# A change to a kernel

A Trainium2 kernel in raw Bass. Each change is traced through the code before it is run; then its result is given, and at the end why.

## The inputs

The reference program's inputs, by name, type and shape:

~~~text
L0_attn_x: float32 [8, 512, 128]
L0_attn_norm_w: float32 [128]
L0_attn_in_proj_w: float32 [772, 128]
L0_attn_conv_w: float32 [256, 1, 4]
L0_attn_conv_b: float32 [256]
L0_attn_A_log: float32 [4]
L0_attn_D: float32 [4]
L0_attn_dt_bias: float32 [4]
L0_attn_out_proj_w: float32 [128, 256]
L0_ffn_Wg: float32 [8, 128]
L0_ffn_W1: float32 [8, 512, 128]
L0_ffn_b1: float32 [8, 512]
L0_ffn_Wo: float32 [128, 256]
L0_ffn_bo: float32 [128]
L1_attn_ln_w: float32 [128]
L1_attn_ln_b: float32 [128]
L1_attn_Wh: float32 [128, 512]
L1_attn_bh: float32 [512]
L1_attn_Wqk: float32 [128, 128]
L1_attn_bqk: float32 [128]
L1_attn_qk_w: float32 [4, 128]
L1_attn_qk_b: float32 [4, 128]
L1_attn_rel_table: float32 [32]
L1_attn_Wout: float32 [256, 128]
L1_attn_bout: float32 [128]
L1_ffn_w_gate: int32 [384, 128]
L1_ffn_w_up: int32 [384, 128]
L1_ffn_w_down: int32 [128, 384]
~~~

## The kernel

This version passes the check below. Parts that the changes do not touch are left out, as marked.

~~~python
import concourse.bass as bass
from concourse import mybir
from contextlib import ExitStack
ALU = mybir.AluOpType
ACT = mybir.ActivationFunctionType
AX = mybir.AxisListType
F32 = mybir.dt.float32
F32R = mybir.dt.float32r
BF16 = mybir.dt.bfloat16
I32 = mybir.dt.int32
U32 = mybir.dt.uint32
P = 128
SEQS, TOK = 8, 512
CH = TOK // P
NT = SEQS * CH
HEADS, HD = 4, 64
INNER = HEADS * HD
EXPERTS, HID = 8, 256
GROUP = 32
FFN = 384
LN_EPS, RMS_EPS, TOP_EPS = 1e-5, 1e-6, 1e-9
FAR = -1e30
SPLIT = 4
GSEQS = (SPLIT, SEQS - SPLIT)
# ... lines 25 to 36 left out
BUCKETS = t5_buckets()
def build(nc, x_in, vectors, rows, in_wT, W1T, b1, squares, W4, b4, Wff, out):
    ctx = ExitStack()
    with ctx:
        def sb(name, shape, dt=F32):
            return ctx.enter_context(nc.sbuf_tensor(name, shape, dt))
        def sem(name):
            return ctx.enter_context(nc.semaphore(name))
# ... lines 45 to 49 left out
        def bank(b):
            return ps[:, b, :]
        ident = sb("ident", [P, P])
# ... lines 53 to 57 left out
        centre, avgrow, cumneg, allneg = squares4[:, 0], squares4[0:1, 1], squares4[:, 2], squares4[:, 3]
        lg, top = (squares4[:, 2 * k:2 * k + 2].rearrange("p a (s c e) -> p (a s) c e", s=SEQS // 2, c=CH) for k in range(2))
        far4 = sb("far4", [P, HEADS, P], BF16)
# ... lines 61 to 75 left out
        normw, convb, dskip, lnw, lnb = (columns[:, a:b] for a, b in ((0, 1), (9, 11), (11, 13), (13, 14), (14, 15)))
# ... lines 77 to 79 left out
        alog, dtb, table = shared[:, 0:4], shared[:, 4:8], shared[0:GROUP, 8:40]
        bo_rows, bout_rows = shared[:, 40:168], shared[:, 168:296]
        out_weights = sb("out_weights", [P, 6, P])
        w_out, w_o, w_att = (out_weights[:, 2 * k:2 * k + 2] for k in range(3))
        w4 = sb("w4", [P, 648])
        wg = w4[:, 640:648]
        w4s = sb("w4s", [P, 640])
        w4_hi = sb("w4_hi", [P, 640], F32R)
        w4_lo = sb("w4_lo", [P, 640], F32R)
        shifted = sb("shifted", [GROUP, 65])
        wffn = sb("wffn", [P, 3 * FFN])
        wffn_i = wffn[:].bitcast(I32)
        wff, wdn = wffn[:, 0:2 * FFN], wffn[:, 2 * FFN:].rearrange("p (m n) -> p m n", m=3)
        wff_hi = sb("wff_hi", [P, 2 * FFN], F32R)
        wff_lo = sb("wff_lo", [P, 2 * FFN], F32R)
        Zr = [sb(f"Z{k}", [P, CH, P]) for k in range(4)]
        Z = Zr[0]
        add = sb("add", [P, CH, P])
        z_cols, near, before = w_in[:, 0:TOK], w_in[:, TOK:TOK + P], w_in[:, TOK + P:TOK + 2 * P]
# ... lines 99 to 102 left out
        lndiff = sb("lndiff", [P, 1])
# ... lines 104 to 134 left out
        scratch = nc.dram_tensor("rel_scratch", [GROUP * 65], F32, kind="Internal").ap()
# ... lines 136 to 143 left out
        NC = NT * HEADS
        dt_t, ecum_t, etail_t, dec_t = (sb(n, [P, SEQS, CH, HEADS]) for n in ("dt_t", "ecum_t", "etail_t", "dec_t"))
        expA = sb("expA", [P, HEADS])
        parts = sb("parts", [P, NT, P], BF16)
# ... lines 148 to 154 stand in the diff
        lnb_avg = gz[1][:, 0, 0:P]
        Bf = sb("Bf", [P, TOK])
# ... lines 157 to 165 left out
        HALF = NC // 2
        sm = [tails[:, :, 0:HALF], Zr[3][:].rearrange("p c d -> p (c d)").rearrange("p (k n) -> p k n", k=8)]
        assert NC == P
# ... lines 169 to 172 left out
        Edec = sb("Edec", [P, 2, HEADS, P])
# ... lines 174 to 202 left out
        x_loaded, w1_loaded, weights_loaded, rel_written, rel_loaded = (
            sem(n) for n in ("x_loaded", "w1_loaded", "weights_loaded", "rel_written", "rel_loaded"))
        consts, fillers = sem("consts"), sem("fillers")
        set_v, set_t, set_a, set_g = sem("set_v"), sem("set_t"), sem("set_a"), sem("set_g")
        parts_written, rows_moved = ([sem(f"{n}{b}") for b in range(2)] for n in ("parts_written", "rows_moved"))
        out_stored = sem("out_stored")
        x_new, stats_made, mv_made, scale_made, z_made = (
            sem(n) for n in ("x_new", "stats_made", "mv_made", "scale_made", "z_made"))
        zT_made, hi_made, lo_made = sem("zT_made"), sem("hi_made"), sem("lo_made")
        zvar0_made, zpow0_made, cumexp_made = (sem(n) for n in ("zvar0_made", "zpow0_made", "cumexp_made"))
        resB_made, resB_tile, resC_made, rstats_made, rmv_made = (
# ... lines 214 to 220 stand in the diff
        xs_made, ladd_made, x_final = sem("xs_made"), sem("ladd_made"), sem("x_final")
        taps_made, conv2_made = sem("A_taps"), sem("A_conv2")
        early_loaded, resA_made = sem("early_loaded"), sem("resA_made")
        proj_made, tap_made, conv_made, bc_made, th_made, xc_made, tz_made, gz_made = (
            sem("A_" + n) for n in ("proj", "tap", "conv", "bc", "th", "xc", "tz", "gz"))
        G_made, T_made, D_made, E_made, M_made, dtx_made, btok_made, wdtx_made = (
            sem("A_" + n) for n in ("G", "T", "D", "E", "M", "dtx", "btok", "wdtx"))
        Y_made, y1_made, y_made, S_made, sd_made, st_made, YT_made, yf_made, yg_made, out_made = (
            sem("A_" + n) for n in ("Y", "y1", "y", "S", "sd", "st", "YT", "yf", "yg", "out"))
        logits_made, lg_read, gate_v, gate_a, pick_made, rank_made, rk_read, dest_made, z_cols_made, below_made, z_cols_T = (
            sem("G_" + n) for n in ("logits", "lg", "gate_v", "gate_a", "pick", "rank", "rk", "dest", "z_cols", "below", "z_cols_T"))
        table_v, table_made, back_made, cleared = sem("table_v"), sem("table_made"), sem("back_made"), [sem(f"cleared{g}") for g in range(2)]
        scattered = [sem(f"scattered{k}") for k in range(4)]
        slot_loaded = [sem(f"slot_loaded{k}") for k in range(AHEAD)]
        slot_stored = [sem(f"slot_stored{k}") for k in range(4)]
        zvar_made, zpow_made, rvar_made, rpow_made, ln_step = (
            sem(n) for n in ("zvar", "zpow", "rvar", "rpow", "ln_step"))
        slotT_made, slot_hi, slot_lo, h_made, tanh_made, g_made = (
            sem("S_" + n) for n in ("slotT", "hi", "lo", "h", "tanh", "g"))
        gathered = [sem(f"gathered{k}") for k in range(CH)]
        acc_made, accT_in_psum, accT_made, moe_made = (sem("B_" + n) for n in ("acc", "accTp", "accT", "moe"))
        cproj_made, cact_made, var_made, s1_made, s2_made, lkT_made, lkt_made, att_made = (
            sem("C_" + n) for n in ("proj", "act", "var", "s1", "s2", "lkT", "lkt", "att"))
        kv_made, kvs_made, o_made, og_made, cout_made, cz_made, czb_made = (
            sem("C_" + n) for n in ("kv", "kvs", "o", "og", "out", "cz", "czb"))
        gu_made, sg_made, hf_made, dn_made = (
            sem("D_" + n) for n in ("gu", "sg", "hf", "dn"))
# ... lines 248 to 250 left out
        NEARLY, NLOADS = 4, 4
# ... lines 252 to 306 left out
        def _(sp):
# ... lines 308 to 318 left out
            def next_w1(j):
                sp.wait_ge(w1_loaded, 16 * j)
# ... lines 321 to 327 stand in the diff
            next_w1(1)
            next_x(2)
            for dst, src in ((out_weights[:], squares.rearrange("k p n -> p k n")), (w4[:], W4), (b4r[:], b4),
                             (wffn_i, Wff)):
                sp.dma_start(dst, src).then_inc(weights_loaded, 16)
# ... lines 333 to 335 left out
            sp.wait_ge(fillers, 1)
            for b in range(2):
# ... lines 338 to 342 left out
                sp.dma_start(parts[0:3 * HEADS, b * NT // 2:(b + 1) * NT // 2, :],
                             parts_scratch[half].rearrange("(t r n) -> r t n", r=3 * HEADS, n=P)).then_inc(rows_moved[b], 16)
            sp.wait_ge(shifted_made, 2 + len(set(BUCKETS[16:])))
            sp.dma_start(scratch.rearrange("(p n) -> p n", n=65), shifted[:]).then_inc(rel_written, 16)
            sp.wait_ge(rel_written, 16)
            sp.wait_ge(fillers, 1)
            for g in range(P // GROUP):
                sp.dma_start(near[GROUP * g:GROUP * (g + 1), GROUP * g:GROUP * (g + 1)],
                             scratch[0:GROUP * 64].rearrange("(p n) -> p n", n=64)[:, 0:GROUP])\
                  .then_inc(rel_loaded, 16)
            for g in range(2):
                for first in range(0, GROWS[g], CLEAR):
                    sp.dma_start(z_rows[g][first:first + CLEAR, :].rearrange("(p r) d -> p r d", p=P),
                                 zero[:].unsqueeze(1).to_broadcast([P, CLEAR // P, P])).then_inc(cleared[g], 16)
# ... lines 357 to 373 left out
            def store_pair(g, j, many):
                r = ring(g, j)
                sp.wait_ge(g_made, GFIRST[g] + j + many)
                sp.dma_start(g_rows[g][j * P:(j + many) * P, :].rearrange("(k p) d -> p k d", p=P),
                             slot_g[:, r % 8:r % 8 + many]).then_inc(slot_stored[r // 2 % 4], 16)
# ... lines 379 to 394 left out
        def _(pool):
# ... lines 396 to 402 left out
            pool.affine_select(out=ident[:], in_=ident[:], compare_op=ALU.not_equal, fill=1.0, base=0,
                               pattern=[[-1, P]], channel_multiplier=1).then_inc(consts, 1)
            pool.affine_select(out=centre, in_=centre, compare_op=ALU.not_equal, fill=1.0 - 1.0 / P, base=0,
                               pattern=[[-1, P]], channel_multiplier=1).then_inc(set_g, 1)
            pool.affine_select(out=cumneg, in_=allneg, compare_op=ALU.is_ge, fill=0.0, base=0,
                               pattern=[[1, P]], channel_multiplier=-1).then_inc(consts, 1)
            pool.iota(tilei, pattern=[[1, 64]], base=0, channel_multiplier=0).then_inc(consts, 1)
            pool.wait_ge(consts, 3)
            pool.tensor_copy(tilef[:], tilei).then_inc(consts, 1)
            pool.tensor_copy(identb[:], ident[:]).then_inc(consts, 1)
            def power0(i):
                pool.wait_ge(zvar0_made, i + 1)
                if i > 1:
                    pool.wait_ge(xs_made, i - 1)
                    pool.wait_ge(z_made, (i - 1) * CH)
                pool.tensor_tensor(rstds0[:, i % 2], vars_t[:], mhalf[:], ALU.pow).then_inc(zpow0_made, 1)
# ... lines 419 to 448 left out
            def gate(step, place):
# ... lines 450 to 453 left out
                        power(1, i)
                if place == 1:
# ... lines 456 to 495 stand in the diff
            def decayedA(i, c):
                pool.wait_ge(dtx_made, i * CH + c + 1)
                pool.wait_ge(S_made, i * 3 + c)
                pool.tensor_tensor(wdtx[:].rearrange("p (h d) -> p h d", h=HEADS),
                                   dtx[:, c % 2].rearrange("p (h d) -> p h d", h=HEADS),
                                   etail_t[:, i, c, :].unsqueeze(2).to_broadcast([P, HEADS, HD]), ALU.mult)\
                    .then_inc(wdtx_made, 1)
            def convA(i, k):
                if k == 1:
                    pool.wait_ge(tap_made, i * 2 + 2)
                else:
                    pool.wait_ge(conv2_made, i * 3 + k - 1)
                pool.wait_ge(taps_made, i * 3 + k)
                pool.tensor_tensor(u[:, 1, k:], u[:, 1, k:], taps[k - 1][:, 0:TOK - k], ALU.add).then_inc(conv2_made, 1)
            def stepA(i, c, par, first=False, last=False):
                gate(i * CH + c, 0)
                if c + 1 < CH - 1:
                    decayedA(i, c + 1)
                    pool.wait_ge(st_made, i * 3 + c + 1)
                    pool.tensor_tensor(Sd.rearrange("p (h d) -> p h d", h=HEADS),
                                       St.rearrange("p (h d) -> p h d", h=HEADS),
                                       dec_t[:, i, c + 1, :].unsqueeze(2).to_broadcast([P, HEADS, HD]), ALU.mult)\
                        .then_inc(sd_made, 1)
                elif c == CH - 1 and not last:
                    decayedA(i + 1, 0)
                if c == 1 and not last:
                    convA(i + 1, 1)
                if not (first and c == 0):
                    gateA(i * CH + c - 1, (c + 3) % CH, par if c > 0 else 1 - par)
                if c == 1 and not last:
                    convA(i + 1, 2)
                    convA(i + 1, 3)
# ... lines 528 to 531 left out
            def stageA(i, par, first=False, last=False):
                for c in range(CH):
                    stepA(i, c, par, first, last)
            for k in range(1, 4):
# ... lines 536 to 548 stand in the diff
                gate(step, 0)
                gate(step, 1)
            for t in range(2 * CH + 3):
# ... lines 552 to 597 left out
        def _(act):
            def hi(stage, i, dst, free=None, value=0):
# ... lines 600 to 602 left out
                act.activation(dst, bank(5), ACT.Copy).then_inc(hi_made, 1)
            def z(stage, i, tiles=range(CH)):
# ... lines 605 to 623 left out
                for c in tiles:
                    act.activation(dst[:, c], X[:, i, c], ACT.Identity, bias=bias[:, c:c + 1],
                                   scale=rstd[:, c:c + 1]).then_inc(z_made, 1)
            def input_z(i, c, made):
                act.activation(z1[:, c], X[:, i, c], ACT.Identity, bias=x_shift[:, i, c:c + 1],
                               scale=x_rstd[:, i, c:c + 1]).then_inc(made, 1)
            def gate(step, place):
                for i, at in gate_at(step):
                    if place == 0 and at in (5, 6):
                        z(1, i, range(2 * at - 10, 2 * at - 8))
                    if place == 0 and at == 7:
                        act.wait_ge(z_cols_T, i + 1)
                        act.wait_ge(logits_made, i)
# ... lines 637 to 642 stand in the diff
            def w1_part(i):
                act.wait_ge(fold_made, i + 1)
                act.activation(w1_hi[:, i, :], bank(i % 2), ACT.Copy).then_inc(w1hi_made, 1)
            def dt_exp(b):
                act.wait_ge(step_v, 17 * b + 2)
                act.activation(sm[b][:, 1], sm[b][:, 0], ACT.Abs).then_inc(step_a, 1)
                act.wait_ge(step_a, 2 * b + 1)
                act.activation(sm[b][:, 2], sm[b][:, 1], ACT.Exp, scale=-1.0).then_inc(step_a, 1)
            def cum_exp(b):
                part = slice(b * SEQS // 2, (b + 1) * SEQS // 2)
                act.wait_ge(cum_copied, 2 * b + 2)
                for dst, src in ((ecum_t, sm[b][:, 3]), (etail_t, sm[b][:, 4]), (dec_t, bank(CUM_BANKS[b])[:, HALF:2 * HALF])):
                    act.activation(dst[:, part].rearrange("p s c h -> p (s c h)"), src, ACT.Exp).then_inc(cumexp_made, 1)
            def stage0(i):
                if i > 1:
                    act.wait_ge(dt_made, i - 1)
                hi(0, i, XT_hi[:, i, :])
                if i + 1 < SEQS:
# ... lines 661 to 672 stand in the diff
                act.wait_ge(xc_made, i * 2)
                act.activation(u[:, half], bank(half), ACT.Identity, bias=convb[:, half:half + 1],
                               scale=convw[:, half, 3:4]).then_inc(tap_made, 1)
                if half == 1:
                    act.wait_ge(conv2_made, i * 3)
                    for k in range(1, 4):
                        act.activation(taps[k - 1], bank(1), ACT.Identity,
                                       scale=convw[:, 1, 3 - k:4 - k]).then_inc(taps_made, 1)
# ... lines 681 to 687 stand in the diff
                    act.wait_ge(yf_made, free)
                act.activation(xc[par][:, half], u[:, half], ACT.Tanh).then_inc(th_made, 1)
            def bcA(i, n, par):
# ... lines 691 to 694 left out
                elif not isinstance(i, int) or i > 0:
                    act.wait_ge(Y_made, (i - 1) * CH)
                act.activation((Bf, Cf[par])[n][:], bank(n), ACT.Copy).then_inc(bc_made, 1)
            def tzA(i, half, par, free):
# ... lines 699 to 701 left out
                act.activation(gz[par][:, half], bank(half), ACT.Tanh, scale=0.5).then_inc(tz_made, 1)
            def decayA(i, c):
                if c < CH - 1:
# ... lines 705 to 707 left out
                    act.activation(Btok[:, (i * 3 + c) % 2], bank(3)[:, INNER:INNER + P], ACT.Copy).then_inc(btok_made, 1)
# ... lines 709 to 711 left out
            def stepA(i, c, par, first=False, last=False):
# ... lines 713 to 717 left out
                if c == 0:
# ... lines 719 to 721 left out
                    act.activation(ytok[:, 0], bank(6)[:, 0:INNER], ACT.Copy).then_inc(y_made, 1)
                    act.wait_ge(S_made, i * 3 + 1)
                    act.activation(St, bank(7)[:, 0:INNER], ACT.Copy).then_inc(st_made, 1)
# ... lines 725 to 737 left out
            def stageA(i, par, first=False, last=False):
                for c in range(CH):
                    stepA(i, c, par, first, last)
            for half in range(2):
                tanhA(0, half, 0, None)
            bcA(0, 0, 0)
# ... lines 744 to 754 stand in the diff
                act.wait_ge(slotT_made, n + 1)
                if n > 1:
                    act.wait_ge(h_made, quad_end(n - 2))
                act.activation(ZT_hi[n % 2][:], bank(4), ACT.Copy).then_inc(slot_hi, 1)
            def slot_tanh(n):
# ... lines 760 to 762 left out
                act.activation(half_tanh[:, n % 4], bank(H_BANKS[n % 4])[:, HID:2 * HID], ACT.Tanh, scale=0.5).then_inc(tanh_made, 1)
            def accT_copy(t, b):
# ... lines 765 to 767 left out
                act.activation(accT[:, t % 2], bank(b)[:, 0:HID].rearrange("p (k n) -> p k n", k=2), ACT.Copy)\
# ... lines 769 to 773 left out
            for n, (g, q) in enumerate(QUADS):
# ... lines 775 to 874 left out
        def _(dve):
            steps_ln = [0]
            def ln_op(ins):
                steps_ln[0] += 1
                ins.then_inc(ln_step, 1)
# ... lines 880 to 939 left out
            def lo(stage, i, dst, src):
# ... lines 941 to 1041 left out
            def slot_table(g, part):
                T, done = GTILES[g], g * 15
                seqs = slice(g * SPLIT, SPLIT + g * (SEQS - SPLIT))
                many = GSEQS[g] * 2 * CH
# ... lines 1046 to 1081 left out
                else:
# ... lines 1083 to 1085 left out
                    dve.reduce_sum(right[:, 0:many], moved, AX.X).then_inc(table_v, 1)
# ... lines 1087 to 1124 left out
            def w1lo(i):
                dve.wait_ge(w1hi_made, i + 1)
                dve.tensor_tensor(w1_lo[:, i, :], bank(i % 2), w1_hi[:, i, :].bitcast(F32), ALU.subtract).then_inc(w1lo_made, 1)
            cb = lambda a: a.unsqueeze(1).to_broadcast([P, NT // 2, HEADS])
            th3 = lambda a: a.rearrange("p (t h) -> p t h", h=HEADS)
            steps = [0]
            def step(ins):
                steps[0] += 1
                ins.then_inc(step_v, 1)
                dve.wait_ge(step_v, steps[0])
            def dt_in(b):
                dve.wait_ge(dt_made, (b + 1) * SEQS // 2)
# ... lines 1137 to 1159 stand in the diff
                dve.wait_ge(cum_in_psum, 2 * b + 2)
                dve.tensor_copy(m[:, 3], cum[:, 0:HALF]).then_inc(cum_copied, 1)
                dve.wait_ge(cum_copied, 2 * b + 1)
                dve.tensor_tensor(m[:, 4], cum[:, HALF:2 * HALF], m[:, 3], ALU.subtract).then_inc(cum_copied, 1)
                dve.tensor_copy(cparts[b][:, 0], m[:, 3]).then_inc(parts_made, 1)
                dve.wait_ge(parts_made, done + 1)
                dve.tensor_tensor(m[:, 5], m[:, 3], cparts[b][:, 0], ALU.subtract).then_inc(parts_made, 1)
                dve.wait_ge(parts_made, done + 2)
                dve.tensor_copy(cparts[b][:, 1], m[:, 5]).then_inc(parts_made, 1)
                dve.wait_ge(parts_made, done + 3)
                dve.tensor_tensor(m[:, 6], m[:, 5], cparts[b][:, 1], ALU.subtract).then_inc(parts_made, 1)
                dve.wait_ge(parts_made, done + 4)
                dve.tensor_copy(cparts[b][:, 2], m[:, 6]).then_inc(parts_made, 1)
# ... lines 1173 to 1194 stand in the diff
                        dve.wait_ge(x_loaded, (i + 4) * 8)
                    bn_stats(0, i + 2)
                if i + 1 < SEQS:
                    scales0(i + 1)
# ... lines 1199 to 1215 stand in the diff
            bn_stats(0, 0)
            vars0(0)
            dve.wait_ge(early_loaded, 16 * NEARLY)
            dve.tensor_scalar(w_in[:], w_in[:], normw[:], None, ALU.mult).then_inc(set_v, 1)
            scales0(0)
            bn_stats(0, 1)
# ... lines 1222 to 1231 stand in the diff
                else:
                    dve.wait_ge(conv_made, i * 3 + k - 1)
# ... lines 1234 to 1245 stand in the diff
            def heads(a):
                return a.rearrange("p (h d) -> p h d", h=HEADS)
            def byhead(a, i, c):
                return a[:, i, c, :].unsqueeze(2).to_broadcast([P, HEADS, HD])
# ... lines 1250 to 1257 left out
            def chunk_in(i, c):
# ... lines 1259 to 1265 left out
                dve.tensor_tensor(heads(dtx[:, c % 2]), heads(bank(3)[:, 0:INNER]), byhead(dt_t, i, c), ALU.mult)\
# ... lines 1267 to 1273 left out
            def residA(t, i, c):
                dve.wait_ge(out_made, t + 1)
                dve.wait_ge(YT_made, min(t + 2, NT))
# ... lines 1277 to 1286 left out
            def stepA(i, c, par, first=False, last=False):
# ... lines 1288 to 1311 left out
                if c == 0 and not last:
                    convA(i + 1, 1)
                if c == 1 and not last:
                    convA(i + 1, 2)
                    convA(i + 1, 3)
# ... lines 1317 to 1321 left out
                    gzA(i + 1, 1 - par, 1)
                gate(t, 2)
# ... lines 1324 to 1336 stand in the diff
            stageA(0, 0, first=True)
            for i in range(1, SEQS):
                stageA(i, i % 2, last=i == SEQS - 1)
            def slot_rest(n):
# ... lines 1341 to 1343 left out
                dve.tensor_tensor(ZT_lo[n % 2][:], bank(4), ZT_hi[n % 2][:].bitcast(F32), ALU.subtract).then_inc(slot_lo, 1)
# ... lines 1345 to 1522 left out
        def _(pe):
# ... lines 1524 to 1528 left out
            def keep_busy(many, b):
                for k in range(many):
                    pe.matmul(bank(b).rearrange("p (k n) -> p k n", k=4), identb[:],
                              identb[:].unsqueeze(1).to_broadcast([P, 4, P]), start=True, stop=True)
# ... lines 1533 to 1540 left out
            def gate(step, place):
                for i, at in gate_at(step):
                    if place == at - 7 and at in (8, 9):
                        if step < NT:
                            pe.wait_ge(yf_made, 2 * (step - 1))
                        else:
                            pe.wait_ge(resA_made, NT)
# ... lines 1548 to 1578 left out
                    if place == 0 and at == 7:
# ... lines 1580 to 1582 left out
                        for c in range(CH):
                            ins = pe.transpose(bank(7)[:, cols(c)], Zr[i % 4][:, c], ident[:])
                        ins.then_inc(z_cols_T, 1)
            def zt(par, c=None):
                part = slice(0, TOK) if c is None else cols(c)
                return ZT_hi[par][:, part], ZT_lo[par][:, part]
# ... lines 1589 to 1595 stand in the diff
            def parts_T(b):
                pe.wait_ge(parts_made, 6 * b + 5)
                for q in range(3):
# ... lines 1599 to 1615 stand in the diff
                    dst = bank(2 + i // 4)[:, 0:2 * HALF].rearrange("p (s c r) -> p s c r", s=SEQS // 2, c=CH)[:, i % 4, c]
                    zh, zl = XT_hi[:, i, cols(c)], XT_lo[:, i, cols(c)]
                    pe.matmul(dst[:, 0:2 * HEADS], zh, w_dt[:].rearrange("p k h -> p (k h)"), start=True, stop=False,
                              skip_group_check=True)
                    ins = pe.matmul(dst[:, 0:HEADS], zl, w_dt[:, 0], start=False, stop=True, skip_group_check=True)
                ins.then_inc(dt_made, 1)
# ... lines 1622 to 1628 stand in the diff
                    pe.matmul(dst, avgrow, b4r[:, part], start=False, stop=True)
                pe.matmul(bank(6)[:, P:P + EXPERTS], centre, wg[:], start=True, stop=True).then_inc(set_t, 1)
            PROJ = [256, 384, 512, 640, 0, 128]
            def projA(i, k):
                used = [(gz_made, i * 2 - 1), (gz_made, i * 2), (conv_made, i * 3 + 3), (taps_made, i * 3 + 3),
                        (bc_made, i * 2 + 1), (bc_made, i * 2 + 2)][k]
                if not (k < 2 and isinstance(i, int) and i == 0):
                    pe.wait_ge(*used)
                col = PROJ[k]
                split3(bank(k % 2), (w_in_hi[:, col:col + P], w_in_lo[:, col:col + P]),
                       (XT_hi[:, i, :], XT_lo[:, i, :])).then_inc(proj_made, 1)
            def chunk_in(i, c, par):
                t = i * CH + c
                if c == 0:
                    pe.wait_ge(xc_made, i * 2 + 2)
                    pe.wait_ge(bc_made, i * 2 + 1)
                    if i == 0:
                        pe.wait_ge(step_v, 17 + 2)
# ... lines 1647 to 1685 left out
            def stepA(i, c, par, first=False, last=False):
# ... lines 1687 to 1708 left out
                if not last:
                    for k in ((0,), (1,), (2, 3, 4), (5,))[c]:
                        projA(i + 1, k)
# ... lines 1712 to 1718 left out
                if not (first and c == 0):
                    yT_A(t - 1, (c + 3) % CH)
# ... lines 1721 to 1741 stand in the diff
                stageA(i, i % 2, last=i == SEQS - 1)
            def slot_T(n):
                g, q = QUADS[n]
                pe.wait_ge(slot_loaded[n % AHEAD], quad_loads(n))
                pe.wait_ge(slot_lo, n)
                if n == 0:
                    pe.wait_ge(E_made, NT)
                tiles = quad_tiles(g, q)
                for j in tiles:
                    ins = pe.transpose(bank(4)[:, cols(j % 4)], slot_z[n % AHEAD][:, j % 4], ident[:])
                ins.then_inc(slotT_made, 1)
            def slot_h(n, quad, j, expert):
                if n == 0:
                    pe.wait_ge(gz_made, 2 * SEQS)
                elif n == 2:
                    pe.wait_ge(dtx_made, NT)
                    pe.wait_ge(btok_made, 3 * SEQS)
                elif n == 3:
                    pe.wait_ge(M_made, NT)
                elif n > 3:
                    pe.wait_ge(g_made, n - 3)
                if j == 0:
                    pe.wait_ge(w1lo_made, SEQS)
# ... lines 1765 to 1775 left out
            def moe_out(t, b):
                pe.wait_ge(accT_made, t + 1)
                if t == 0:
                    pe.wait_ge(resA_made, NT)
# ... lines 1780 to 1996 left out
~~~

## The check

Each version is built for the chip and then run in the instruction-level simulator with its race detector on. The run must end, and the outputs must be finite and agree with the reference within bounds. A version can fail by a data race, a semaphore race, a deadlock, NaN or inf, wrong values, a read of memory that it has not written, or a refusal by the build. The simulator fills memory that was never written with NaN and refuses most reads of bytes that still belong to an earlier tile. The race detector takes semaphore waits and drains, with what follows from them, as order. Queue order serves between TensorE's matmuls and transposes, except in the row-tile case below; on another engine it does not order a compute instruction's write after an earlier compute instruction's read, whatever the distance. It also counts as data races, when nothing orders them, two engines on one PSUM bank and 32-partition quadrant, reads included; two matmuls from different row tiles of one tiling mode into one bank and quadrant; and two Pool instructions in which different Q7 cores both read or both write the same 16 partitions, the cores being counted from each operand's start partition. A wait on an engine's compute instruction covers its earlier compute instructions. Most reads of SBUF or PSUM bytes last written under another tensor's name are refused, padding included.

## Change 1, to the kernel above

~~~diff
--- before.py
+++ after.py
@@ -148,7 +148,9 @@
         headrows = sb("headrows", [P, HEADS, P], BF16)
         headrows_neg = sb("headrows_neg", [P, HEADS, P], BF16)
         work = sb("work", [P, 8, TOK])
-        b1r = work[0:1]
+        b1r, b1_avg = work[0:EXPERTS, 0], work[0:EXPERTS, 1]
+        b1_hi, b1_lo = (w[0:EXPERTS, 0:512] for w in (w4_hi, w4_lo))
+        one_hot = [w[0:EXPERTS, 0:512].rearrange("p (e n) -> p e n", n=P) for w in (wff_hi, wff_lo)]
         u = work[:, 0:2]
         xc = [work[:, 2:4], work[:, 4:6]]
         gz = [work[:, 6:8], sb("gz1", [P, 2, TOK])[:]]
@@ -214,7 +216,7 @@
             sem(n) for n in ("resB_made", "resB_tile", "resC_made", "rstats_made", "rmv_made"))
         fold_made, w1hi_made, w1lo_made, dt_made = (
             sem(n) for n in ("fold_made", "w1hi_made", "w1lo_made", "dt_made"))
-        step_v, step_a = sem("step_v"), sem("step_a")
+        step_v, step_a, step_p, bias_made, weights_made = (sem(n) for n in ("step_v", "step_a", "step_p", "bias_made", "weights_made"))
         expA_made, cum_in_psum, cum_copied, parts_made, partsT_in_psum, shifted_made, wlo_made, resD_made = (
             sem(n) for n in ("expA_made", "cum_in_psum", "cum_copied", "parts_made", "partsT_in_psum", "shifted_made",
                              "wlo_made", "resD_made"))
@@ -321,7 +323,7 @@
                 w1_pair(j)
             x_pair(0)
             for dst, src in ((columns[:], vectors), (w_in[:], in_wT), (shared[:], rows.to_broadcast([P, 296])),
-                             (b1r.rearrange("p e n -> p (e n)"), b1)):
+                             (b1r, b1.rearrange("o (e n) -> (o e) n", e=EXPERTS))):
                 sp.dma_start(dst, src).then_inc(early_loaded, 16)
             w1_pair(0)
             next_x(1)
@@ -456,40 +458,81 @@
                     for i, c in SCATTER_AT.get(step, ()):
                         scatter(i, c)
             power0(0)
+            pool.wait_ge(bias_made, 4)
+            pool.tensor_tensor(b1_lo, b1_avg, b1_hi.bitcast(F32), ALU.subtract).then_inc(bias_made, 1)
             pool.wait_ge(set_a, 2)
             pool.tensor_tensor(w_dt[:, 1], w_in[:, 768:772], w_dt[:, 0].bitcast(F32), ALU.subtract).then_inc(wlo_made, 1)
             pool.tensor_tensor(w_in_lo[:], w_in[:], w_in_hi[:].bitcast(F32), ALU.subtract).then_inc(wlo_made, 1)
-            for i in range(1, SEQS):
-                power0(i)
+            power0(1)
+            pool.memset(shifted[:], 0.0).then_inc(shifted_made, 1)
+            pool.wait_ge(early_loaded, 16 * NEARLY)
+            pool.wait_ge(shifted_made, 1)
+            root = float(P) ** 0.5
+            pool.tensor_scalar(shifted[:, 0:16], table[:, 0:16], root, None, ALU.mult).then_inc(shifted_made, 1)
+            for k in sorted(set(BUCKETS[16:])):
+                first, many = BUCKETS.index(k), BUCKETS.count(k)
+                pool.tensor_scalar(shifted[:, first:first + many], table[:, k:k + 1].to_broadcast([GROUP, many]),
+                                   root, None, ALU.mult).then_inc(shifted_made, 1)
+            power0(2)
             pool.tensor_copy(iota8[:], tilef[:, 0:EXPERTS]).then_inc(consts, 1)
             for g in range(2):
                 pool.tensor_scalar(regions[:, g], tilef[:, 0:EXPERTS], float(GCAP[g]), None, ALU.mult)\
                     .then_inc(consts, 1)
             pool.memset(counts[:], 0.0).then_inc(consts, 1)
+            power0(3)
             pool.memset(onesb[:], 1.0).then_inc(consts, 1)
             pool.memset(upto[:], 1.0).then_inc(consts, 1)
+            pool.memset(parts[:].bitcast(F32), 0.0).then_inc(set_g, 1)
+            pool.memset(near, FAR).then_inc(fillers, 1)
+            power0(4)
+            pool.memset(headrows[:], 1.0).then_inc(set_g, 1)
+            pool.memset(far4[:], 0.0).then_inc(set_g, 1)
+            pool.memset(before, 1.0 / GROUP).then_inc(fillers, 1)
+            power0(5)
+            pool.wait_ge(set_g, 10)
+            pool.affine_select(out=headrows[:], in_=headrows[:], compare_op=ALU.is_ge, fill=0.0, base=0,
+                               pattern=[[-3, HEADS], [0, P]], channel_multiplier=1).then_inc(set_g, 1)
+            power0(6)
+            pool.affine_select(out=far4[:], in_=far4[:], compare_op=ALU.is_ge, fill=FAR, base=0,
+                               pattern=[[0, HEADS], [1, P]], channel_multiplier=-1).then_inc(set_g, 1)
+            power0(7)
+            pool.wait_ge(set_g, 12)
+            pool.affine_select(out=headrows[:], in_=headrows[:], compare_op=ALU.is_ge, fill=0.0, base=2,
+                               pattern=[[3, HEADS], [0, P]], channel_multiplier=-1).then_inc(set_g, 1)
+            pool.wait_ge(set_g, 13)
+            pool.tensor_scalar(headrows_neg[:], headrows[:], -1.0, None, ALU.mult).then_inc(set_g, 1)
+            steps_p = [0]
+            def step(ins):
+                steps_p[0] += 1
+                ins.then_inc(step_p, 1)
+                pool.wait_ge(step_p, steps_p[0])
+            def late_dt():
+                m = sm[1]
+                dt = dt_t[:, SEQS // 2:].rearrange("p s c h -> p (s c h)")
+                pool.wait_ge(step_v, 21)
+                step(pool.tensor_tensor(m[:, 7], m[:, 2], m[:, 6], ALU.mult))
+                step(pool.tensor_tensor(m[:, 5], m[:, 7], m[:, 7], ALU.mult))
+                step(pool.tensor_scalar(m[:, 6], m[:, 5], 1.0 / 15, 1.0 / 13, ALU.mult, ALU.add))
+                for k in (11, 9, 7, 5, 3):
+                    step(pool.tensor_tensor(m[:, 6], m[:, 6], m[:, 5], ALU.mult))
+                    step(pool.tensor_scalar(m[:, 6], m[:, 6], 1.0 / k, None, ALU.add))
+                step(pool.tensor_tensor(m[:, 6], m[:, 6], m[:, 5], ALU.mult))
+                step(pool.tensor_scalar(m[:, 6], m[:, 6], 1.0, 2.0, ALU.add, ALU.mult))
+                step(pool.tensor_tensor(m[:, 6], m[:, 6], m[:, 7], ALU.mult))
+                step(pool.tensor_scalar(m[:, 1], m[:, 0], 0.0, None, ALU.max))
+                step(pool.tensor_tensor(dt, m[:, 6], m[:, 1], ALU.add))
+                step(pool.tensor_tensor(m[:, 7].rearrange("p (t h) -> p t h", h=HEADS),
+                                        dt.rearrange("p (t h) -> p t h", h=HEADS),
+                                        expA[:].unsqueeze(1).to_broadcast([P, NT // 2, HEADS]), ALU.mult))
+                assert steps_p[0] == 19
+            late_dt()
             pool.wait_ge(consts, 11)
             pool.affine_select(out=upto[:], in_=upto[:], compare_op=ALU.is_ge, fill=0.0, base=0,
                                pattern=[[1, EXPERTS], [-1, EXPERTS]], channel_multiplier=0).then_inc(consts, 1)
             pool.affine_select(out=earlier[:], in_=onesb[:], compare_op=ALU.is_ge, fill=0.0, base=-1,
                                pattern=[[1, P]], channel_multiplier=-1).then_inc(consts, 1)
-            pool.memset(parts[:].bitcast(F32), 0.0).then_inc(set_g, 1)
-            pool.memset(headrows[:], 1.0).then_inc(set_g, 1)
-            pool.memset(far4[:], 0.0).then_inc(set_g, 1)
-            pool.wait_ge(set_g, 10)
-            pool.affine_select(out=headrows[:], in_=headrows[:], compare_op=ALU.is_ge, fill=0.0, base=0,
-                               pattern=[[-3, HEADS], [0, P]], channel_multiplier=1).then_inc(set_g, 1)
-            pool.affine_select(out=far4[:], in_=far4[:], compare_op=ALU.is_ge, fill=FAR, base=0,
-                               pattern=[[0, HEADS], [1, P]], channel_multiplier=-1).then_inc(set_g, 1)
-            pool.wait_ge(set_g, 12)
-            pool.affine_select(out=headrows[:], in_=headrows[:], compare_op=ALU.is_ge, fill=0.0, base=2,
-                               pattern=[[3, HEADS], [0, P]], channel_multiplier=-1).then_inc(set_g, 1)
-            pool.wait_ge(set_g, 13)
-            pool.tensor_scalar(headrows_neg[:], headrows[:], -1.0, None, ALU.mult).then_inc(set_g, 1)
             pool.wait_ge(set_g, 14)
-            pool.memset(near, FAR).then_inc(fillers, 1)
-            pool.memset(before, 1.0 / GROUP).then_inc(fillers, 1)
-            pool.wait_ge(fillers, 2)
+            pool.wait_ge(consts, 13)
             for g in range(P // GROUP):
                 pool.memset(before[GROUP * g:GROUP * (g + 1), 0:GROUP * (g + 1)], 0.0).then_inc(fillers, 1)
             pool.wait_ge(fillers, 2 + P // GROUP)
@@ -536,13 +579,14 @@
                 convA(0, k)
             decayedA(0, 0)
             stageA(0, 0, first=True)
-            for n, (lo, w, hi) in enumerate(((wff_lo, wff, wff_hi), (w4_lo, w4s, w4_hi))):
-                pool.wait_ge(set_a, n + 3)
-                pool.tensor_tensor(lo[:], w[:], hi[:].bitcast(F32), ALU.subtract).then_inc(wlo_made, 1)
             pool.wait_ge(rel_loaded, 16 * (P // GROUP))
             pool.affine_select(out=near, in_=near, compare_op=ALU.is_ge, fill=FAR, base=0,
                                pattern=[[1, P]], channel_multiplier=-1).then_inc(fillers, 1)
-            for i in range(1, SEQS):
+            stageA(1, 1)
+            for n, (lo, w, hi) in enumerate(((w4_lo, w4s, w4_hi), (wff_lo, wff, wff_hi))):
+                pool.wait_ge(set_a, n + 3)
+                pool.tensor_tensor(lo[:], w[:], hi[:].bitcast(F32), ALU.subtract).then_inc(wlo_made, 1)
+            for i in range(2, SEQS):
                 stageA(i, i % 2, last=i == SEQS - 1)
             gateA(NT - 1, CH - 1, 1)
             for step in range(NT, GATE_END):
@@ -637,6 +681,13 @@
                         act.activation(z_cols, bank(7), ACT.Copy).then_inc(z_cols_made, 1)
             act.wait_ge(early_loaded, 16 * NEARLY)
             act.activation(expA[:], alog[:], ACT.Exp).then_inc(expA_made, 1)
+            act.wait_ge(consts, 1)
+            for k in range(2):
+                act.activation(one_hot[k], ident[0:EXPERTS, 4 * k:4 * k + 4].unsqueeze(2).to_broadcast([EXPERTS, 4, P]), ACT.Copy)\
+                   .then_inc(bias_made, 1)
+            act.activation(b1_avg, b1r, ACT.Copy, scale=1.0 / P).then_inc(bias_made, 1)
+            act.wait_ge(bias_made, 3)
+            act.activation(b1_hi, b1_avg, ACT.Copy).then_inc(bias_made, 1)
             act.wait_ge(set_v, 1)
             act.activation(w_in_hi[:], w_in[:], ACT.Copy).then_inc(set_a, 1)
             act.activation(w_dt[:, 0], w_in[:, 768:772], ACT.Copy).then_inc(set_a, 1)
@@ -661,12 +712,11 @@
                     z(0, i + 1)
                 if i == 4:
                     dt_exp(0)
-                if i == 6:
-                    cum_exp(0)
                 w1_part(i)
             z(0, 0)
             for i in range(SEQS):
                 stage0(i)
+            cum_exp(0)
             dt_exp(1)
             def tapA(i, half):
                 act.wait_ge(proj_made, i * 6 + half + 1)
@@ -681,7 +731,6 @@
             act.wait_ge(set_v, 3)
             for half in range(2):
                 tapA(0, half)
-            cum_exp(1)
             def tanhA(i, half, par, free):
                 act.wait_ge((conv_made, conv2_made)[half], i * 3 + 3)
                 if free is not None:
@@ -744,11 +793,16 @@
             bcA(0, 1, 0)
             tzA(0, 0, 0, None)
             tzA(0, 1, 0, None)
+            cum_exp(1)
             decayA(0, 0)
-            for n, (h, w) in enumerate(((wff_hi, wff), (w4_hi, w4s))):
-                act.wait_ge(set_v, (7, 9)[n])
-                act.activation(h[:], w[:], ACT.Copy).then_inc(set_a, 1)
+            act.wait_ge(weights_loaded, 16 * NLOADS)
+            act.activation(out_weights[:, 0:4], out_weights[:, 0:4], ACT.Copy, scale=0.5).then_inc(weights_made, 1)
             stageA(0, 0, first=True)
+            act.activation(wffn[:], wffn_i, ACT.Copy).then_inc(weights_made, 1)
+            act.wait_ge(set_v, 6)
+            act.activation(w4_hi[:], w4s[:], ACT.Copy).then_inc(set_a, 1)
+            act.wait_ge(weights_made, 2)
+            act.activation(wff_hi[:], wff, ACT.Copy).then_inc(set_a, 1)
             for i in range(1, SEQS):
                 stageA(i, i % 2, last=i == SEQS - 1)
             def slot_halves(n):
@@ -1137,23 +1191,26 @@
                 raw = bank(2 + b)[:, 0:2 * HALF].rearrange("p (t k h) -> p t k h", k=2, h=HEADS)
                 step(dve.tensor_tensor(th3(sm[b][:, 0]), raw[:, :, 0], cb(dtb[:]), ALU.add))
                 step(dve.tensor_tensor(th3(sm[b][:, 0]), th3(sm[b][:, 0]), raw[:, :, 1], ALU.add))
-            def dt_steps(b):
-                m = sm[b]
-                dt = dt_t[:, b * SEQS // 2:(b + 1) * SEQS // 2].rearrange("p s c h -> p (s c h)")
-                dve.wait_ge(step_a, 2 * b + 2)
-                step(dve.tensor_scalar(m[:, 5], m[:, 2], 2.0, None, ALU.add))
-                step(dve.reciprocal(m[:, 6], m[:, 5]))
-                step(dve.tensor_tensor(m[:, 7], m[:, 2], m[:, 6], ALU.mult))
-                step(dve.tensor_tensor(m[:, 5], m[:, 7], m[:, 7], ALU.mult))
-                step(dve.tensor_scalar(m[:, 6], m[:, 5], 1.0 / 15, None, ALU.mult))
-                for k in (13, 11, 9, 7, 5, 3):
-                    step(dve.scalar_tensor_tensor(m[:, 6], m[:, 6], 1.0 / k, m[:, 5], ALU.add, ALU.mult))
-                step(dve.scalar_tensor_tensor(m[:, 6], m[:, 6], 1.0, m[:, 7], ALU.add, ALU.mult))
-                step(dve.tensor_scalar(m[:, 1], m[:, 0], 0.0, None, ALU.max))
-                step(dve.scalar_tensor_tensor(dt, m[:, 6], 2.0, m[:, 1], ALU.mult, ALU.add))
-                dve.wait_ge(expA_made, 1)
-                step(dve.tensor_tensor(th3(m[:, 7]), th3(dt), cb(expA[:]), ALU.mult))
-                assert steps[0] == 17 * (b + 1)
+            def dt_steps(part):
+                m = sm[0]
+                dt = dt_t[:, 0:SEQS // 2].rearrange("p s c h -> p (s c h)")
+                if part == 0:
+                    dve.wait_ge(step_a, 2)
+                    step(dve.tensor_scalar(m[:, 5], m[:, 2], 2.0, None, ALU.add))
+                    step(dve.reciprocal(m[:, 6], m[:, 5]))
+                    step(dve.tensor_tensor(m[:, 7], m[:, 2], m[:, 6], ALU.mult))
+                    step(dve.tensor_tensor(m[:, 5], m[:, 7], m[:, 7], ALU.mult))
+                elif part == 1:
+                    step(dve.tensor_scalar(m[:, 6], m[:, 5], 1.0 / 15, None, ALU.mult))
+                    for k in (13, 11, 9, 7, 5, 3):
+                        step(dve.scalar_tensor_tensor(m[:, 6], m[:, 6], 1.0 / k, m[:, 5], ALU.add, ALU.mult))
+                else:
+                    step(dve.scalar_tensor_tensor(m[:, 6], m[:, 6], 1.0, m[:, 7], ALU.add, ALU.mult))
+                    step(dve.tensor_scalar(m[:, 1], m[:, 0], 0.0, None, ALU.max))
+                    step(dve.scalar_tensor_tensor(dt, m[:, 6], 2.0, m[:, 1], ALU.mult, ALU.add))
+                    dve.wait_ge(expA_made, 1)
+                    step(dve.tensor_tensor(th3(m[:, 7]), th3(dt), cb(expA[:]), ALU.mult))
+                    assert steps[0] == 17
             def cum_parts(b):
                 m, cum = sm[b], bank(CUM_BANKS[b])
                 done = 6 * b
@@ -1173,22 +1230,6 @@
             def parts_rows(b):
                 dve.wait_ge(partsT_in_psum, b + 1)
                 dve.tensor_copy(cpartsT[b], partsT_bank(b).rearrange("p (q n) -> p q n", q=3)).then_inc(parts_made, 1)
-            def other_weights():
-                dve.wait_ge(weights_loaded, 16 * NLOADS)
-                dve.tensor_scalar(out_weights[:, 0:4], out_weights[:, 0:4], 0.5, None, ALU.mult).then_inc(set_v, 1)
-                dve.tensor_scalar(w4s[:], w4[:, 0:640], lnw[:], None, ALU.mult).then_inc(set_v, 1)
-                ln_op(dve.tensor_tensor(lndiff[:], lnw[:], lnb[:], ALU.subtract))
-                dve.wait_ge(ln_step, steps_ln[0])
-                dve.tensor_scalar(lnb_avg, allneg, lndiff[:], 1.0 / P, ALU.mult, ALU.mult).then_inc(set_v, 1)
-                dve.memset(shifted[:], 0.0).then_inc(shifted_made, 1)
-                dve.wait_ge(shifted_made, 1)
-                root = float(P) ** 0.5
-                dve.tensor_scalar(shifted[:, 0:16], table[:, 0:16], root, None, ALU.mult).then_inc(shifted_made, 1)
-                for k in sorted(set(BUCKETS[16:])):
-                    first, many = BUCKETS.index(k), BUCKETS.count(k)
-                    dve.tensor_scalar(shifted[:, first:first + many], table[:, k:k + 1].to_broadcast([GROUP, many]),
-                                      root, None, ALU.mult).then_inc(shifted_made, 1)
-                dve.tensor_copy(wffn[:], wffn_i).then_inc(set_v, 1)
             def stage0(i):
                 if i + 2 < SEQS:
                     if i % 2 == 0:
@@ -1199,17 +1240,17 @@
                 if i + 2 < SEQS:
                     vars0(i + 2)
                 if i == 6:
+                    ln_op(dve.tensor_tensor(lndiff[:], lnw[:], lnb[:], ALU.subtract))
+                    dve.wait_ge(ln_step, steps_ln[0])
+                    dve.tensor_scalar(lnb_avg, allneg, lndiff[:], 1.0 / P, ALU.mult, ALU.mult).then_inc(set_v, 1)
+                if i == 6:
                     dve.tensor_scalar(convw[:], convw[:], 0.5, None, ALU.mult).then_inc(set_v, 1)
                     dve.tensor_scalar(convb[:], convb[:], 0.5, None, ALU.mult).then_inc(set_v, 1)
                 lo(0, i, XT_lo[:, i, :], XT_hi[:, i, :])
                 if i == 4:
                     dt_in(0)
-                if i == 5:
-                    dt_steps(0)
-                if i == 6:
-                    cum_parts(0)
-                if i == 7:
-                    parts_rows(0)
+                if i > 4:
+                    dt_steps(i - 5)
                 if i > 0:
                     w1lo(i - 1)
             dve.wait_ge(x_loaded, 16)
@@ -1222,10 +1263,9 @@
             vars0(1)
             for i in range(SEQS):
                 stage0(i)
+            w1lo(SEQS - 1)
+            cum_parts(0)
             dt_in(1)
-            w1lo(SEQS - 1)
-            dt_steps(1)
-            other_weights()
             def convA(i, k):
                 if k == 1:
                     dve.wait_ge(tap_made, i * 2 + 1)
@@ -1234,12 +1274,17 @@
                 dve.scalar_tensor_tensor(u[:, 0, k:], bank(0)[:, 0:TOK - k], convw[:, 0, 3 - k:4 - k],
                                          u[:, 0, k:], ALU.mult, ALU.add).then_inc(conv_made, 1)
             convA(0, 1)
-            cum_parts(1)
+            dve.wait_ge(step_a, 4)
+            step(dve.tensor_scalar(sm[1][:, 5], sm[1][:, 2], 2.0, None, ALU.add))
+            step(dve.reciprocal(sm[1][:, 6], sm[1][:, 5]))
             convA(0, 2)
+            convA(0, 3)
+            parts_rows(0)
             def add_biases():
                 dve.wait_ge(set_t, 1)
-                dve.tensor_tensor(w4s[:, 0:512], w4s[:, 0:512], bank(7), ALU.add).then_inc(set_v, 1)
-                dve.tensor_tensor(w4s[:, 512:640], w4s[:, 512:640], bank(6)[:, 0:P], ALU.add).then_inc(set_v, 1)
+                dve.scalar_tensor_tensor(w4s[:, 0:512], w4[:, 0:512], lnw[:], bank(7), ALU.mult, ALU.add).then_inc(set_v, 1)
+                dve.scalar_tensor_tensor(w4s[:, 512:640], w4[:, 512:640], lnw[:], bank(6)[:, 0:P], ALU.mult, ALU.add)\
+                   .then_inc(set_v, 1)
                 dve.tensor_copy(wg[:], bank(6)[:, P:P + EXPERTS]).then_inc(set_v, 1)
                 dve.wait_ge(consts, 4)
                 dve.tensor_scalar(tilerow[:], tilef[0:1], float(P * P), None, ALU.mult).then_inc(set_v, 1)
@@ -1324,13 +1369,13 @@
             def stageA(i, par, first=False, last=False):
                 for c in range(CH):
                     stepA(i, c, par, first, last)
-            convA(0, 3)
             xcA(0, 0, 0)
             xcA(0, 0, 1)
-            parts_rows(1)
-            add_biases()
             gzA(0, 0, 0)
             gzA(0, 0, 1)
+            add_biases()
+            cum_parts(1)
+            parts_rows(1)
             chunk_in(0, 0)
             decayed(0, 0)
             dve.wait_ge(consts, 13)
@@ -1589,7 +1634,7 @@
             pe.wait_ge(consts, 5)
             keep_busy(22, 6)
             def dt_cum(b):
-                pe.wait_ge(step_v, 17 * (b + 1))
+                pe.wait_ge(*((step_v, 17), (step_p, 19))[b])
                 cum = bank(CUM_BANKS[b])
                 pe.matmul(cum[:, 0:HALF], cumneg, sm[b][:, 7], start=True, stop=True).then_inc(cum_in_psum, 1)
                 pe.matmul(cum[:, HALF:2 * HALF], allneg, sm[b][:, 7], start=True, stop=True).then_inc(cum_in_psum, 1)
@@ -1599,17 +1644,18 @@
                     ins = pe.transpose(partsT_bank(b)[:, q * P:(q + 1) * P], cparts[b][:, q], identb[:])
                 ins.then_inc(partsT_in_psum, 1)
             def stage0(i):
+                if i > 0:
+                    keep_busy(2, 6)
                 zT(0, i)
                 pe.wait_ge(w1_loaded, (i // 2 + 1) * 16)
                 pe.wait_ge(early_loaded, 16 * NEARLY)
                 if i > 1:
                     pe.wait_ge(w1lo_made, i - 1)
                 pe.matmul(bank(i % 2), centre, w1[:, i, :], start=True, stop=False)
-                pe.matmul(bank(i % 2), avgrow, b1r[:, i, :], start=False, stop=True).then_inc(fold_made, 1)
-                if i == 6:
-                    dt_cum(0)
-                if i == 7:
-                    parts_T(0)
+                pe.wait_ge(bias_made, 5)
+                pe.matmul(bank(i % 2), one_hot[i // 4][:, i % 4], b1_hi, start=False, stop=False)
+                pe.matmul(bank(i % 2), one_hot[i // 4][:, i % 4], b1_lo, start=False, stop=True).then_inc(fold_made, 1)
+                keep_busy(1 if i > 0 else 0, 6)
                 pe.wait_ge(lo_made, i + 1)
                 pe.wait_ge(wlo_made, 2)
                 for c in range(CH):
@@ -1622,7 +1668,8 @@
             for i in range(SEQS):
                 stage0(i)
             def bias_products():
-                pe.wait_ge(set_v, 6)
+                pe.wait_ge(set_v, 4)
+                pe.wait_ge(weights_loaded, 16 * NLOADS)
                 pe.wait_ge(parts_made, 6)
                 for dst, part in ((bank(7), slice(0, 512)), (bank(6)[:, 0:P], slice(512, 640))):
                     pe.matmul(dst, lnb_avg, w4[:, part], start=True, stop=False)
@@ -1721,21 +1768,27 @@
             def stageA(i, par, first=False, last=False):
                 for c in range(CH):
                     stepA(i, c, par, first, last)
+            pe.wait_ge(w1lo_made, SEQS - 1)
+            projA(0, 0)
             pe.wait_ge(w1lo_made, SEQS)
-            projA(0, 0)
             projA(0, 1)
-            dt_cum(1)
-            for k in range(2, 6):
+            dt_cum(0)
+            for k in range(2, 4):
+                projA(0, k)
+            parts_T(0)
+            for k in range(4, 6):
                 projA(0, k)
             pe.wait_ge(lo_made, SEQS)
             pairsA(0, 0)
+            bias_products()
+            dt_cum(1)
             pe.wait_ge(cumexp_made, 6)
             parts_T(1)
-            bias_products()
             pe.wait_ge(rows_moved[0], 16)
             pe.wait_ge(fillers, 1)
             chunk_in(0, 0, 0)
-            pe.wait_ge(set_v, 10)
+            pe.wait_ge(set_v, 8)
+            pe.wait_ge(weights_made, 1)
             pe.wait_ge(consts, 13)
             stageA(0, 0, first=True)
             for i in range(1, SEQS):
~~~

### Trace

1. The hunks, in order.
 - Views: `b1r` becomes `work[0:8, 0]`, `b1_avg` becomes `work[0:8, 1]`. `b1_hi`/`b1_lo` lie in `w4_hi`/`w4_lo`, `one_hot` in `wff_hi`/`wff_lo`.
 - Semaphores: `step_p`, `bias_made`, `weights_made` are new.
 - SP: `b1` loads as [8, 512].
 - Pool: `b1_lo`, `shifted`, interleaved memsets and selects, `late_dt`, later `*_lo` halves in a new order.
 - Act: bias pieces, `cum_exp` moves, scaling of `out_weights`, `wffn` conversion, later hi halves.
 - DVE: `dt_steps` in three parts, `other_weights` gone, `lnb_avg` at i == 6, fused `add_biases`, moved `cum_parts`/`parts_rows`.
 - PE: one-hot bias matmuls, `keep_busy` on bank 6, moved `dt_cum`, `parts_T`, `bias_products`, new counts.

2. Fold values. `one_hot[k][e, j, :]` copies `ident[e, 4k+j]`, so `one_hot[i // 4][:, i % 4]` is 1 only on row e = i. For i = 0, 5, 7 it selects rows 0, 5, 7. The product is `b1[i]/128` on every partition, in hi and lo parts. The removed line used `avgrow` for the same averaged bias. The operands are [8,128] and [8,512], one bank of output, written as float32r by Act or Pool under the names `w4_hi`, `w4_lo`, `wff_hi`, `wff_lo`.

3. Order of the bias pieces. `bias_made` goes 1, 2 (one-hots), 3 (`b1_avg`), 4 (`b1_hi`), all on Act; Pool waits 4 and adds 5; PE waits 5. `ident` is behind `consts` 1, the first Pool increment there. Act waits `bias_made` 3 before rereading `b1_avg`. No foreign increment can meet an earlier wait. `u = work[:, 0:2]` is overwritten by `tapA` after `proj_made`, hence after PE's wait for 5.

4. New counts of `set_v`: `w_in` 1, `lnb_avg` 2, `convw` 3, `convb` 4, `w4s` 5 and 6, `wg` 7, `tilerow` 8. Act still has `act.wait_ge(set_v, 3)` before `tapA(0, half)`, which reads `convb`. Is `convb` raced? `tapA` also waits `proj_made` 1; PE issues that after `pe.wait_ge(w1lo_made, SEQS - 1)`. The stale 3 is harmless.

5. Other `set_v` waits. PE waits 4 for `lnb_avg` and separately `weights_loaded` 64 for `w4`, `b4r`, `wg`. Act waits 6 for all of `w4s`. PE waits 8, past `wg`. The fused adds read `w4` behind `set_t`, which follows PE's load wait, and take one PSUM input each. Hidden waits on `set_v` are not visible.

6. `near` and `before` are columns 512..767 of `w_in`. The memset of `near` now comes soon after `w_in_lo` reads them on Pool, and queue order gives no write-after-read there. In between stands `pool.wait_ge(shifted_made, 1)`, on a Pool memset issued after `w_in_lo`, so the read is covered. Act's reads are covered by `set_a` 2.

7. `fillers` 1 used to follow `set_g` 14; it now precedes `headrows`, `headrows_neg` and `far4`. PE has only `pe.wait_ge(fillers, 1)` before `chunk_in`. Does PE meet unfinished rows? Its earlier `dt_cum(1)` waits `step_p` 19, and `late_dt` is issued after `headrows_neg`. Covered. SP's write into `parts` needs only the `parts` memset, issued before `near`. The removed `fillers` 2 wait is replaced by `set_g` 14, whose instruction follows the `before` memset.

8. Constants. After `parts`, `headrows`, `far4` the count `set_g` is 10 as before, then 11, 12, 13, 14 with waits 12 and 13. `consts` still reaches 11, then 13. `shifted_made` is 1, 2, then one per bucket, matching SP's `2 + len(...)`. All Pool operands of these start at partition 0.

9. `step_v`: `dt_in(0)` 2, the three parts 4+7+4 give 17, `dt_in(1)` 19, add and reciprocal 21. Act's `17 * b + 2` is 2 and 19; `step_a` is 2 and 4. `late_dt` waits 21; its steps are 2 + 1 + 10 + 6 = 19. Its polynomial is s/15+1/13, then times s plus 1/11 down to 1/3, times s, plus 1, times 2, times t: the same series. `expA` has no wait on Pool, but DVE waited `expA_made` before step 17. DVE's rewrite of `sm[1][:, 5]` follows `cum_in_psum` 4, which follows `step_p` 19.

10. Is there a cycle after stage 0? PE runs `projA(0,0)` and `(0,1)`, then `dt_cum(0)` on `step_v` 17. DVE does `w1lo(7)`, `cum_parts(0)`, `dt_in(1)`; Act's `cum_exp(0)` passes, then `dt_exp(1)` at 19, then the taps. DVE does `convA(0,1)`, `step_a` 4, steps 20 and 21, then `convA` 2 and 3, giving `conv_made` 3. That frees `projA(0,2)`, `taps_made` frees `(0,3)`, then `parts_T(0)` meets `parts_rows(0)`. Pool finishes `late_dt`, then its `convA`, freeing `tanhA` and `bcA`, then `projA(0,4)` and `(0,5)`, then `tzA`.

11. Later half: DVE's `gzA`, then `add_biases` on `set_t`; PE's `bias_products` needs `parts_made` 6, already issued. PE's `dt_cum(1)` gives `cum_in_psum` 4, DVE `cum_parts(1)` gives `cum_copied` 4, Act `cum_exp(1)` gives `cumexp_made` 6, PE `parts_T(1)` with `parts_made` 11, DVE `parts_rows(1)`. `cum_parts(1)` waits 7, correctly after `parts_rows(0)` made 6. No cycle.

12. Banks. `projA(0,0)` writes bank 0 after `w1lo(6)`; `(0,1)` bank 1 after `w1lo(7)`. `projA(0,2)` waits for `convA`'s reads. `keep_busy` uses bank 6 inside stage 0, where no printed line reads bank 6. `bias_products` now fills banks 6 and 7 before `dt_cum(1)` and `parts_T(1)`. Could those overwrite them before DVE reads? `CUM_BANKS` and `partsT_bank` are left out. `parts_T(1)` is safe in either case, since it waits `parts_made` 11, issued after `add_biases`; `dt_cum(1)` has no such wait and rests on the unseen bank number.

13. Late weights. `out_weights` is scaled under `weights_loaded`, and PE waits `weights_made` 1. `wffn` converts at 2, which Act waits before `wff_hi`. `set_a` is now 3 for `w4_hi` and 4 for `wff_hi`, matching the reordered Pool loop. The one-hot and `b1` halves were last read before `fold_made` 8, which Act waited on; Pool writes far later. Hidden `wlo_made` consumers cannot be checked; a wait for 4 covers both orders.

14. Weighing. No printed line yields a fault. The riskiest new access is the early `near` memset over `w_in`, closed by `pool.wait_ge(shifted_made, 1)`; next is PE's read behind the weakened `fillers` 1, closed by `step_p` 19. What remains is the unseen bank of `dt_cum(1)` and unseen waits on renumbered semaphores. The forecast is a pass, with a race as the likeliest alternative.

Verdict before the run: it passes the check (chance of passing: 76 in 100).

### Result

The version passed the check. It also gave the right result on a Trainium2 chip.

## Why change 1 passed

A near version deadlocked:

~~~text
DeadlockException: Deadlock detected!
simulate(): machine quiescent with 6 timeline(s) still parked — deadlock:
  Core 0: PE is stuck at I-6873 (EventSemaphore, just before kernel.py:1692): weights_made (Sem140) is 0 and must be >= 1. Nothing found on this core adds to it.
  Core 0: ACT is stuck at I-1840 (Activation, kernel.py:757): A_T (Sem165) is 1 and must be >= 2. PE I-6876 (Matmult, kernel.py:1694) would add 1, but comes 3 instructions after I-6873, where PE is stuck; 30 more instructions would add to it.
[cut]
~~~

From that version to this one:

~~~diff
--- before.py
+++ after.py
@@ -796,5 +796,12 @@
             cum_exp(1)
             decayA(0, 0)
+            act.wait_ge(weights_loaded, 16 * NLOADS)
+            act.activation(out_weights[:, 0:4], out_weights[:, 0:4], ACT.Copy, scale=0.5).then_inc(weights_made, 1)
             stageA(0, 0, first=True)
+            act.activation(wffn[:], wffn_i, ACT.Copy).then_inc(weights_made, 1)
+            act.wait_ge(set_v, 6)
+            act.activation(w4_hi[:], w4s[:], ACT.Copy).then_inc(set_a, 1)
+            act.wait_ge(weights_made, 2)
+            act.activation(wff_hi[:], wff, ACT.Copy).then_inc(set_a, 1)
             for i in range(1, SEQS):
                 stageA(i, i % 2, last=i == SEQS - 1)
~~~

`pe.wait_ge(weights_made, 1)` stands before PE's `stageA(0, 0, first=True)`. The only printed increments are Act's `activation(out_weights[:, 0:4], ...)` and `activation(wffn[:], wffn_i, ...)`. The first comes before Act's `stageA(0, 0, first=True)` and waits only for `weights_loaded`, which PE has already passed in `bias_products`. Act's `decayA(0, 0)` ahead of it uses work that PE issues in `chunk_in(0, 0, 0)`, before PE's wait. So no cycle forms.

The near version lacks the added block. Its message shows PE stuck at I-6873 with `weights_made` at 0 and "Nothing found on this core adds to it". Act then stalls at I-1840 with A_T at 1, needing 2 from PE I-6876, three instructions after PE's stuck wait. The removed `other_weights` on DVE had scaled `out_weights` and converted `wffn`, so its work needs this new home. The rule, from code and message, is that a wait needs a reachable increment.

The early `near` memset is closed by `pool.wait_ge(shifted_made, 1)`, on a memset issued after the `w_in_lo` read. The `set_a` order, `w4_hi` then `wff_hi`, matches Pool's reordered loop.

The trace in hindsight. The forecast was right. Step 13 decided the near version's point by pairing the `out_weights` scaling with PE's wait for 1, though it did not place that increment before Act's `stageA`; steps 10 and 11 traced the other possible cycles. Recounted: `step_v` 2 + 4 + 7 + 4 = 17, `step_p` 19, `set_v` 8, `parts_made` 11, `cumexp_made` 6 all agree. Step 12 rested on the left-out `CUM_BANKS` and `partsT_bank`, and steps 5 and 13 left hidden `set_v` and `wlo_made` waits open. The pass settles those doubts for the simulator, and the right result on the chip was reported separately.

To carry over. When a removed block's work moves to another engine under a new semaphore, find the increment for each new wait and check that it is issued before its engine enters the stage that depends on the waiting engine.
